# A change to a kernel

A Trainium2 kernel in raw Bass. Each change is traced through the code before it is run; then its result is given, and at the end why.

## The inputs

From the reference program:

~~~python
kernel_name = 'mk_recurrent_d1_jaxref_r8_b64d6f'
~~~

The reference program's inputs, by name, type and shape:

~~~text
L0_attn_hidden_states: float32 [4, 512, 256]
L0_attn_W_qkv: float32 [256, 8192]
L0_attn_W_z: float32 [256, 4096]
L0_attn_W_b: float32 [256, 32]
L0_attn_W_a: float32 [256, 32]
L0_attn_conv_w: float32 [8192, 4]
L0_attn_dt_bias: float32 [32]
L0_attn_A_log: float32 [32]
L0_attn_norm_w: float32 [128]
L0_attn_W_out: float32 [4096, 256]
L0_ffn_W_router: float32 [8, 256]
L0_ffn_W_sgate: float32 [1, 256]
L0_ffn_Ws_gate_up: float32 [256, 1408]
L0_ffn_Ws_down: float32 [704, 256]
L0_ffn_We_gate_up: float32 [8, 256, 352]
L0_ffn_We_down: float32 [8, 176, 256]
~~~

## The kernel

This version passes the check below. Parts that the changes do not touch are left out, as marked.

~~~python
from contextlib import ExitStack
import numpy as np
import concourse.bass as bass
from concourse import mybir
F32 = mybir.dt.float32
ALU = mybir.AluOpType
ACT = mybir.ActivationFunctionType
AX = mybir.AxisListType
P = 128
BASE = 4
BATCH, T, D = 4, 512, 256
KT = D // P
NV, NK, KC = 32, 16, 4
REP = NV // NK
C = 128
NC_ = T // C
TILES = BATCH * NC_
U = REP * NC_
STEPS = NK * BATCH
UNITS = STEPS * U
E, I_MOE, I_SH = 8, 176, 704
F = E * I_MOE + I_SH
FT = -(-F // P)
# ... lines 24 to 35 stand in the diff
    def merge(s):
        return ((rq // s) % 2 == 0) & (cq // s == rq // s + 1)
    parts = [r == c, r <= c, r > c, np.ones((P, P), bool), rq == cq, merge(1) * -1.0]
    parts += [merge(s) for s in LEVELS]
    parts += [np.broadcast_to(np.arange(E) - E, (P, E))]
    return np.ascontiguousarray(np.concatenate([np.asarray(x, np.float32) for x in parts], 1))
IDENT, UPTO, AFTER, ONES = (P * k for k in range(4))
IDQ, MERGE1 = 4 * P, 4 * P + Q
# ... lines 44 to 50 stand in the diff
            return ctx.enter_context(nc.sbuf_tensor(name, shape, dt))
        def sem(name):
            return ctx.enter_context(nc.semaphore(name))
# ... lines 54 to 63 left out
        a_b = sb("a_b", [P, UNITS])
        a_a = sb("a_a", [P, UNITS])
        routed = sb("routed", [P, TILES, E + 1])
        dtb = sb("dtb", [P, UNITS])
        a_exp = sb("a_exp", [P, UNITS])
        absu = sb("absu", [P, UNITS])
        em = sb("em", [P, UNITS])
        den = sb("den", [P, UNITS])
# ... lines 72 to 77 stand in the diff
        hot1 = sb("hot1", [P, TILES, E])
        hot2 = sb("hot2", [P, TILES, E])
        comb = sb("comb", [P, TILES, E + 1])
# ... lines 81 to 93 stand in the diff
        @block.sync
        def _(sp):
            for b in range(BATCH):
                sp.dma_start(xs[:, b * NC_:(b + 1) * NC_, :],
                             x[b].rearrange("(c p) d -> p c d", p=P)).then_inc(loaded, 16)
            sp.dma_start(cst[:, :], keep["cst_dram"]).then_inc(w_loaded, 16)
            sp.dma_start(ws[:, :, :], small_w).then_inc(w_loaded, 16)
            sp.dma_start(dtb[:, :], decay_rows[0:1, :].partition_broadcast(P)).then_inc(w_loaded, 16)
            sp.dma_start(a_exp[:, :], decay_rows[1:2, :].partition_broadcast(P)).then_inc(w_loaded, 16)
# ... lines 103 to 109 stand in the diff
            def link(ins):
                chain[0] += 1
                ins.then_inc(vec, 1)
                dve.wait_ge(vec, chain[0])
            dve.wait_ge(loaded, BATCH * 16)
            with dve.Fori(0, TILES) as t:
                nc.vector.bn_stats(stats[:, bass.ds(t, 1), :], xs[:, bass.ds(t, 1), :]).then_inc(small_out, 1)
# ... lines 117 to 152 left out
            nc.vector.tensor_tensor(a_a[:, :], a_a[:, :], dtb[:, :], ALU.add).then_inc(u_ready, 1)
            link(nc.vector.tensor_reduce(top[:, :], routed[:, :, 0:E], AX.X, ALU.max))
            nc.vector.tensor_tensor(pr[:, :, :], routed[:, :, 0:E],
                                    top[:, :].unsqueeze(2).to_broadcast([P, TILES, E]), ALU.subtract).then_inc(logit_ready, 1)
            dve.wait_ge(e_ready, 1)
            link(nc.vector.tensor_scalar(den[:, :], em[:, :], 2.0, None, ALU.add))
            link(nc.vector.reciprocal(den[:, :], den[:, :]))
            link(nc.vector.tensor_tensor(em[:, :], em[:, :], den[:, :], ALU.mult))
            link(nc.vector.tensor_tensor(sq[:, :], em[:, :], em[:, :], ALU.mult))
            link(nc.vector.tensor_scalar(ser[:, :], sq[:, :], 1.0 / 17, None, ALU.mult))
            for odd in (15, 13, 11, 9, 7, 5, 3):
                link(nc.vector.scalar_tensor_tensor(ser[:, :], ser[:, :], 1.0 / odd, sq[:, :], ALU.add, ALU.mult))
            link(nc.vector.scalar_tensor_tensor(ser[:, :], ser[:, :], 1.0, em[:, :], ALU.add, ALU.mult))
            link(nc.vector.tensor_scalar(ser[:, :], ser[:, :], 2.0, None, ALU.mult))
# ... lines 167 to 173 stand in the diff
            link(nc.vector.tensor_tensor(pr[:, :, :], pr[:, :, :], top[:, :].unsqueeze(2).to_broadcast([P, TILES, E]), ALU.mult))
            iota = cst[:, IOTA:IOTA + E].unsqueeze(1).to_broadcast([P, TILES, E])
            def pick(hot, src):
                link(nc.vector.tensor_reduce(top[:, :], src[:, :, :], AX.X, ALU.max))
                topb = top[:, :].unsqueeze(2).to_broadcast([P, TILES, E])
                link(nc.vector.tensor_tensor(hit[:, :, :], src[:, :, :], topb, ALU.is_equal))
                link(nc.vector.tensor_tensor(hit[:, :, :], hit[:, :, :], iota, ALU.mult))
                link(nc.vector.tensor_reduce(top[:, :], hit[:, :, :], AX.X, ALU.min))
                link(nc.vector.tensor_tensor(hot[:, :, :], iota, topb, ALU.is_equal))
            pick(hot1, pr)
            link(nc.vector.scalar_tensor_tensor(hot2[:, :, :], hot1[:, :, :], -2.0, pr[:, :, :], ALU.mult, ALU.add))
            link(nc.vector.tensor_copy(comb[:, :, 0:E], hot2[:, :, :]))
            pick(hot2, comb[:, :, 0:E])
# ... lines 187 to 192 stand in the diff
        @block.gpsimd
        def _(pool):
# ... lines 195 to 197 left out
        def _(act):
            act.sem_inc(xt_kept, BASE)
            with act.Fori(0, BATCH) as b:
                for c in range(NC_):
                    k = c % 2
                    act.wait_ge(xnt_ps, b * NC_ + c + 1 + BASE)
                    act.wait_ge(small_ps, b * NC_ + max(c - 1, 0) + BASE)
                    nc.scalar.activation(xt[:, k, :], ps_t[k][:, 0:D], ACT.Copy).then_inc(xt_ready, 1)
                    nc.scalar.activation(xnT[:, :, bass.ds((b * NC_ + c) * P, P)],
                                         ps_t[k][:, 0:D].rearrange("p (k t) -> p k t", k=KT), ACT.Copy).then_inc(xt_kept, 1)
            act.wait_ge(small_out, 4 * TILES)
            act.wait_ge(w_loaded, 64)
            def units(ap):
                return ap.rearrange("p (s u) -> p s u", u=U)
            nc.scalar.activation(prep[:, 0:STEPS, BETA * U:(BETA + 1) * U], units(a_b[:, :]), ACT.Sigmoid).then_inc(act_s, 1)
            nc.scalar.activation(comb[:, :, E:E + 1], routed[:, :, E:E + 1], ACT.Sigmoid).then_inc(sg_ready, 1)
            act.wait_ge(u_ready, 1)
            nc.scalar.activation(absu[:, :], a_a[:, :], ACT.Abs).then_inc(act_s, 1)
            act.wait_ge(act_s, 2)
            nc.scalar.activation(em[:, :], absu[:, :], ACT.Exp, scale=-1.0).then_inc(e_ready, 1)
# ... lines 218 to 229 stand in the diff
            nc.scalar.activation(combT[0:rest, 1, :], ps_s[1][0:rest, 0:P], ACT.Copy).then_inc(comb_out, 1)
        @block.tensor
        def _(pe):
            ident = cst[:, IDENT:IDENT + P]
            pe.sem_inc(xnt_ps, BASE)
            pe.sem_inc(small_ps, BASE)
            pe.wait_ge(w_loaded, 64)
            with pe.Fori(0, BATCH) as b:
                def transpose_tile(c):
                    k = c % 2
                    pe.wait_ge(xn_ready, b * NC_ + c + 1)
                    pe.wait_ge(xt_kept, b * NC_ + max(c - 1, 0) + BASE)
# ... lines 242 to 253 left out
                for c in range(NC_):
                    if c < NC_ - 1:
# ... lines 256 to 263 stand in the diff
            rest = TILES * (E + 1) - P
            nc.tensor.transpose(ps_s[0][:, 0:P], flat[:, 0:P], ident)
            nc.tensor.transpose(ps_s[1][0:rest, 0:P], flat[:, P:P + rest], ident).then_inc(comb_ps, 1)
def ffn_block(nc, wg_dram, wu_dram, wd_dram, keep, comb_rows):
    xnT, gate = keep["xnT"], keep["gate"]
    spans = []
    for j in range(FT):
        at = j * P
        while at < (j + 1) * P:
# ... lines 273 to 275 left out
            at = end
    GROUPS = ((0, 1), (1, 4), (4, 9), (9, FT))
    comb_v = comb_rows.rearrange("(t e) c -> t e c", e=E + 1)
    with ExitStack() as ctx:
        def sb(name, shape, dt=F32):
            return ctx.enter_context(nc.sbuf_tensor(name, shape, dt))
        def sem(name):
            return ctx.enter_context(nc.semaphore(name))
# ... lines 284 to 287 left out
        scale = sb("scale", [P, FT, T])
        silu_g = sb("silu_g", [P, 2, T])
        ps_g = [ctx.enter_context(nc.psum_tensor(f"fps_g{k}", [P, 512], F32)) for k in range(2)]
        ps_u = [ctx.enter_context(nc.psum_tensor(f"fps_u{k}", [P, 512], F32)) for k in range(2)]
        ps_o = [ctx.enter_context(nc.psum_tensor(f"fps_o{k}", [P, 512], F32)) for k in range(2)]
        w_in, wd_in, scale_in = [sem(f"ffn_w_in{k}") for k in range(len(GROUPS))], sem("wd_in"), sem("scale_in")
# ... lines 294 to 297 left out
        def _(sp):
            for k, (j0, j1) in enumerate(GROUPS):
                cols = slice(j0 * P, j1 * P)
# ... lines 301 to 304 left out
        def _(pool):
            with pool.Fori(0, BATCH) as b:
                pool.wait_ge(hid_done, b * FT + BASE)
                for j, p0, p1, e in spans:
                    src = comb_v[bass.ds(b * NC_, NC_), e, :].unsqueeze(0).to_broadcast([p1 - p0, NC_, P])
# ... lines 310 to 340 left out
        def _(pe):
            pe.sem_inc(o_ps, BASE)
            with pe.Fori(0, BATCH) as b:
                for j in range(FT):
                    for k, (j0, _) in enumerate(GROUPS):
                        if j == j0:
                            pe.wait_ge(w_in[k], 32)
                    pe.wait_ge(silu_done, b * FT + max(j - 1, 0) + BASE)
                    pe.wait_ge(prod_done, b * FT + max(j - 1, 0) + BASE)
                    for w, ps, done in ((wg, ps_g, g_ps), (wu, ps_u, u_ps)):
                        for m in range(KT):
                            last = nc.tensor.matmul(ps[j % 2][:, :], w[:, m, j * P:(j + 1) * P],
                                                    xnT[:, m, bass.ds(b * T, T)], start=(m == 0), stop=(m == KT - 1))
                        last.then_inc(done, 1)
                pe.wait_ge(wd_in, 16)
                for c in range(NC_):
                    pe.wait_ge(gate_done, b * NC_ + max(c - 1, 0) + BASE)
                    if c == 0:
                        pe.wait_ge(hid_done, b * FT + FT + BASE)
                    for j in range(FT):
# ... lines 361 to 367 stand in the diff
            return ctx.enter_context(nc.sbuf_tensor(name, shape, dt))
        def sem(name):
            return ctx.enter_context(nc.semaphore(name))
        acc = sb("acc", [P, TILES, D])
        w_in = sb("w_in", [P, KT * 4 * P + 4 * KC])
        w_z = sb("w_z", [P, KT, REP * P])
        w_out = sb("w_out", [P, REP, D])
        w_outn = sb("w_outn", [P, REP, D])
        norm_w = sb("norm_w", [P, 1])
        cols = [sb(f"cols{k}", [P, KINDS * U]) for k in range(BATCH)]
        eps8 = sb("eps8", [P, U])
        mhalf8 = sb("mhalf8", [P, U])
# ... lines 380 to 386 stand in the diff
        mixed = sb("mixed", [P, 2, T])
        q_sq, k_sq = sb("q_sq", [P, NC_]), sb("k_sq", [P, NC_])
# ... lines 389 to 397 left out
        scores = [sb(f"scores{k}", [P, U, C]) for k in range(2)]
# ... lines 399 to 420 left out
        ps = [ctx.enter_context(nc.psum_tensor(f"rps{k}", [P, 512], F32)) for k in range(8)]
        TRI, SCAN, OUT = 0, 6, 7
        ORDER = (1, 0, 2, 3)
# ... lines 424 to 435 stand in the diff
            sem(s) for s in ("z_ps", "ks_ps", "qs_ps", "u_ps", "s_ps", "o_ps", "gT_ps", "out_ps"))
        decay_done, conv0_done, mixed_done, ksq_done, qsq_done, v_done = (
            sem(s) for s in ("decay_done", "conv0_done", "mixed_done", "ksq_done", "qsq_done", "v_done"))
        wq_done, w32_done, w64_done = (sem(s) for s in ("wq_done", "w32_done", "w64_done"))
        z_done, fs_done, upd_done, osq_done, gT_done, wout_done = (
            sem(s) for s in ("z_done", "fs_done", "upd_done", "osq_done", "gT_done", "wout_done"))
        tap_done, b_done, m_done, kw_done, beta_done = (
# ... lines 443 to 456 stand in the diff
        @block.sync
        def _(sp):
            sp.dma_start(norm_w[:, :], norm_dram).then_inc(norm_in, 16)
            sp.dma_start(w_in[:, :], w_in_dram[0]).then_inc(win_in, 16)
# ... lines 461 to 466 stand in the diff
                    p = b % 2
                    n = counts(i, b)
                    def after(signal, value):
                        sp.wait_ge(signal, sp.snap(value))
                        sp.sem_inc(passed, 1)
                    step = sp.snap(i * BATCH + (b + 1))
                    after(upd_done, n(4))
# ... lines 474 to 481 stand in the diff
                    after(b_done, n(2) + 2)
                    for rows in BLOCKS:
                        sp.dma_start(bq[rows, :, :], bmat[rows, :, rows]).then_inc(diag_in, 16)
                    if b == BATCH - 1:
                        after(proj_ps, n(4) + 4)
                        after(tap_done, n(12) + 12)
                        head = sp.snap(i + 1)
                        sp.dma_start(w_in[:, :], w_in_dram[bass.ds(head, 1)].rearrange("o p n -> (o p) n")).then_inc(win_in, 16)
                    if b == 0:
                        after(z_ps, n(2) + 2)
                        sp.dma_start(w_z[:, :, :], w_z_dram[bass.ds(i, 1)].rearrange("o p k n -> (o p) k n")).then_inc(wz_in, 16)
                    after(xqT_done, n(XT) + XT)
                    for rows in BLOCKS[:2]:
# ... lines 495 to 502 stand in the diff
            sp.wait_ge(final, BATCH)
            for b in range(BATCH):
                sp.dma_start(out[b].rearrange("(c p) d -> p c d", p=P), acc[:, b * NC_:(b + 1) * NC_, :]).then_inc(stored, 16)
            sp.wait_ge(stored, 16 * BATCH)
        @block.tensor
        def _(pe):
            ident = cst[:, IDENT:IDENT + P]
            def scan_parts(r, n):
# ... lines 511 to 529 left out
                def attend(c):
                    pe.wait_ge(upd_done, n(4) + c + 1)
                    if c < NC_ - 1:
                        for g in range(REP):
                            last = nc.tensor.matmul(ps[SCAN][:, (REP + g) * P:(REP + g + 1) * P], kw[r][:, g * NC_ + c, :],
# ... lines 535 to 541 stand in the diff
                        last = nc.tensor.matmul(ps[OUT][:, g * P:(g + 1) * P], scores[r][:, g * NC_ + c, :],
                                                upd[:, g * P:(g + 1) * P], start=True, stop=True)
                    last.then_inc(o_ps, 1)
# ... lines 545 to 552 left out
            def project_out(n, c, loads):
                if c == 0:
                    pe.wait_ge(gT_done, n(2) + 2)
                    pe.wait_ge(wout_done, loads)
# ... lines 557 to 578 left out
            def join_x(n):
                pe.wait_ge(w32_done, n(1) + 1)
                pe.sem_inc(pe_passed, 1)
                for u in range(U):
                    at = slice((U + u) * Q, (U + u + 1) * Q)
# ... lines 584 to 586 left out
                last.then_inc(x32_ps, 1)
            def halves_w(n):
                pe.wait_ge(x32_done, n(3) + 1)
                pe.wait_ge(full_in, n(96))
                pe.wait_ge(z_done, n(2))
                pe.sem_inc(pe_passed, 1)
# ... lines 593 to 595 left out
                last.then_inc(w64_ps, 1)
            def halves_x(n, r):
                pe.wait_ge(w64_done, n(1) + 1)
                pe.wait_ge(x32_done, n(3) + 3)
                pe.sem_inc(pe_passed, 1)
                for u in range(U):
# ... lines 602 to 617 stand in the diff
                    n = counts(i, b)
                    read_state, solve, attend = scan_parts(r, n)
                    def project(j):
                        if j == 1:
# ... lines 622 to 628 stand in the diff
                            pe.wait_ge(x64_done, n(1) + 1)
                        for m in range(KT):
                            last = nc.tensor.matmul(ps[PROJ_BANK[j]][:, :], w_in[:, m * 4 * P + j * P:m * 4 * P + (j + 1) * P],
                                                    xnT[:, m, b * T:(b + 1) * T], start=(m == 0), stop=(m == KT - 1))
                        last.then_inc(proj_ps, 1)
                    def by_token(j):
# ... lines 635 to 641 left out
                        if j == 3:
                            pe.wait_ge(m_done, n(2) + 2)
                        src = qkT[p][:, j, :] if j < 2 else mixed[:, j - 2, :]
                        for c in range(NC_):
                            last = nc.tensor.transpose(ps[TOK_BANK[j]][:, c * C:(c + 1) * C], src[:, c * C:(c + 1) * C], ident)
                        last.then_inc((q_ps, k_ps, v_ps, v_ps)[j], 1)
# ... lines 648 to 654 stand in the diff
                        for c in range(NC_):
                            cs = slice(c * C, (c + 1) * C)
                            last = nc.tensor.matmul(ps[(QK_BANK, KK_BANK)[j]][:, cs], qkT[p][:, 1, cs], qkT[p][:, j, cs], start=True, stop=True)
                        last.then_inc((qk_ps, kk_ps)[j], 1)
                    def merge_w(lv):
                        pe.wait_ge(bqs_done, n(NL) + lv + 1)
# ... lines 661 to 663 left out
                        pe.sem_inc(pe_passed, 1)
# ... lines 665 to 668 left out
                        last.then_inc(wq_ps, 1)
# ... lines 670 to 677 left out
                    loads = i + (1 if b < 2 else 2)
# ... lines 679 to 723 left out
                    project_z(tb, 3)
                    by_token(3)
# ... lines 726 to 736 stand in the diff
            join_w(n)
            join_x(n)
            halves_w(n)
# ... lines 740 to 746 stand in the diff
                project_z(BATCH - 1, c)
                if c == 1:
# ... lines 749 to 767 left out
        def _(act):
            def col(k, kind, u):
                return cols[k][:, kind * U + u:kind * U + u + 1]
            def scan_parts(k, n):
# ... lines 772 to 775 left out
                def take_state_part(c):
                    act.wait_ge(qs_ps, n(3) + c)
                    act.wait_ge(o_done, n(4) + c)
                    for g in range(REP):
                        nc.scalar.activation(from_state[:, g * P:(g + 1) * P], ps[OUT][:, (REP + g) * P:(REP + g + 1) * P], ACT.Copy,
                                             scale=col(k, GAM, g * NC_ + c)).then_inc(fs_done, 1)
# ... lines 782 to 792 left out
            def take_transposes(n, g):
                act.wait_ge(out_ps, n(2))
                act.wait_ge(gT_ps, n(2) + g + 1)
                nc.scalar.activation(gatedT[:, g, :], ps[GT_BANK[g]][:, :], ACT.Copy).then_inc(gT_done, 1)
# ... lines 797 to 801 left out
            def take_join(n):
                act.wait_ge(w32_ps, n(1) + 1)
                act.wait_ge(xq_ps, n(NL))
                nc.scalar.activation(wq[:, :, :], ps[TRI][:, 0:U * Q].rearrange("p (u t) -> p u t", u=U), ACT.Copy,
                                     scale=-1.0).then_inc(w32_done, 1)
            def take_halves(n):
                act.wait_ge(w64_ps, n(1) + 1)
# ... lines 809 to 819 stand in the diff
            for s in (decay_done, conv0_done, mixed_done, ksq_done, qsq_done, v_done, wq_done, w32_done, w64_done,
                      z_done, fs_done, upd_done, osq_done, gT_done):
                act.sem_inc(s, BASE)
# ... lines 823 to 830 stand in the diff
                    n = counts(i, b)
                    take_updates, take_state_part, squares = scan_parts((b - 1) % BATCH, n)
                    def first_tap(j):
                        act.wait_ge(proj_ps, n(4) + ORDER.index(j) + 1)
                        act.wait_ge(mixed_done, n(4))
                        act.wait_ge(ksq_done, n(1))
                        act.wait_ge(qsq_done, n(1))
                        nc.scalar.activation(conv[:, j, :], ps[PROJ_BANK[j]][:, :], ACT.Copy,
                                             scale=w_in[:, KT * 4 * P + j * KC + KC - 1:KT * 4 * P + (j + 1) * KC]).then_inc(conv0_done, 1)
                    def silu(j):
# ... lines 841 to 844 left out
                        else:
                            act.wait_ge(v_ps, n(2))
                            dst = mixed[:, j - 2, :]
                        nc.scalar.activation(dst, conv[:, j, :], ACT.Silu).then_inc(mixed_done, 1)
                    def squares_by_token(j):
# ... lines 850 to 856 left out
                        sums, done = ((q_sq, qsq_done), (k_sq, ksq_done))[j]
# ... lines 858 to 861 left out
                    def take_v(j):
# ... lines 863 to 865 left out
                        for c in range(NC_):
                            last = nc.scalar.activation(v[p][:, j * NC_ + c, :], ps[TOK_BANK[2 + j]][:, c * C:(c + 1) * C], ACT.Copy,
                                                        scale=k_norm[:, c:c + 1])
                        last.then_inc(v_done, 1)
                    def take_merge(lv):
# ... lines 871 to 873 left out
                        nc.scalar.activation(wq[:, :, :], ps[TRI][:, 0:U * Q].rearrange("p (u t) -> p u t", u=U), ACT.Copy,
                                             scale=-1.0).then_inc(wq_done, 1)
# ... lines 876 to 906 left out
                    gate_z(n, 1)
                    take_updates(3)
# ... lines 909 to 916 stand in the diff
            take_halves(n)
            take_transposes(n, 0)
# ... lines 919 to 929 left out
        def _(dve):
            def col(k, kind, u):
                return cols[k][:, kind * U + u:kind * U + u + 1]
# ... lines 933 to 972 left out
            def add_out(n, tb, h):
                dve.wait_ge(out_ps, n(2) + h + 1)
                at = slice(tb * NC_ + 2 * h, tb * NC_ + 2 * h + 2)
# ... lines 976 to 1000 left out
            with dve.Fori(0, NK) as i:
                for b in range(BATCH):
# ... lines 1003 to 1031 left out
                    def b_of_head(g):
                        us = slice(g * NC_, (g + 1) * NC_)
# ... lines 1034 to 1037 left out
                    def scores_of_head(g):
                        us = slice(g * NC_, (g + 1) * NC_)
                        dve.wait_ge(qk_ps, n(1) + 1)
                        nc.vector.tensor_tensor(scores[p][:, us, :], chunks(ps[QK_BANK][:, :]), decay_b[:, us, :], ALU.mult).then_inc(m_done, 1)
                    def decayed_k(g):
                        us = slice(g * NC_, (g + 1) * NC_)
# ... lines 1044 to 1108 left out
            for b in range(BATCH):
                at = slice(b * NC_, (b + 1) * NC_)
                nc.vector.tensor_tensor(acc[:, at, :], acc[:, at, :], gate[:, at, :], ALU.mult).then_inc(acc_done, 1)
            dve.wait_ge(x_in, 16 * BATCH)
            dve.wait_ge(acc_done, n(2) + 2 + BATCH)
            for b in range(BATCH):
                row = acc[:, b * NC_:(b + 1) * NC_, :].rearrange("p c d -> p (c d)")
                nc.vector.tensor_tensor(row, row, x_back[b], ALU.add).then_inc(final, 1)
        @block.gpsimd
        def _(pool):
            def output_norms(n, r):
                pool.wait_ge(osq_done, n(4) + 4)
                pool.wait_ge(gated_done, n(8) + 8)
                nc.gpsimd.tensor_tensor(o_t[:, :], o_sq[:, :], q_mean2[r][:, :], ALU.mult).then_inc(o_pow, 1)
                pool.wait_ge(o_pow, n(4) + 1)
                nc.gpsimd.tensor_tensor(o_t[:, :], o_t[:, :], eps8[:, :], ALU.add).then_inc(o_pow, 1)
                pool.wait_ge(o_pow, n(4) + 2)
# ... lines 1126 to 1144 stand in the diff
                    n = counts(i, b)
                    def two_heads(small):
                        return small[:, :].unsqueeze(1).to_broadcast([P, REP, NC_])
                    def by_head(row):
                        return row.rearrange("p (g c) -> p g c", g=REP)
                    def decays_by_beta(g):
                        us = slice(g * NC_, (g + 1) * NC_)
                        pool.wait_ge(beta_done, n(4) + 3)
                        pool.wait_ge(decay_done, n(2) + g + 1)
                        pool.wait_ge(m_done, n(2))
                        nc.gpsimd.tensor_tensor(decay_b[:, us, :], decay[:, us, :],
                                                beta_k2[:, us].unsqueeze(2).to_broadcast([P, NC_, C]), ALU.mult).then_inc(db_done, 1)
                    def k_norms():
                        pool.wait_ge(beta_done, n(4) + 1)
                        pool.wait_ge(v_done, n(2))
                        nc.gpsimd.tensor_tensor(k_norm[:, :], k_t[:, :], half4[:, :], ALU.pow).then_inc(k_pow, 1)
                        pool.sem_inc(k_pow, 1)
                    def q_norms():
# ... lines 1163 to 1169 left out
                        nc.gpsimd.tensor_tensor(q_t[:, :], q_rinv[:, :], q_rinv[:, :], ALU.mult).then_inc(q_pow, 1)
                        pool.wait_ge(q_pow, n(5) + 4)
                        nc.gpsimd.tensor_tensor(by_head(q_mean2[p][:, :]), two_heads(q_t), by_head(inv128[:, :]),
                                                ALU.mult).then_inc(q_pow, 1)
# ... lines 1174 to 1176 left out
                    def pairs():
                        pool.wait_ge(diag_in, i * (64 * BATCH) + 64 * (b + 1))
                        pool.wait_ge(x32_ps, n(1) + 1)
                        pool.wait_ge(w64_ps, n(1) + 1)
                        masked(bq1, MERGE1).then_inc(x0_done, 1)
                        pool.wait_ge(x0_done, n(2) + 1)
                        nc.gpsimd.tensor_tensor(xq[:, :, :], bq1[:, :, :], cst[:, IDQ:IDQ + Q].unsqueeze(1).to_broadcast([P, U, Q]),
                                                ALU.add).then_inc(x0_done, 1)
                    def mask_level(lv):
# ... lines 1186 to 1199 stand in the diff
                    mask_level(2)
# ... lines 1201 to 1207 stand in the diff
_INS = ["x", "small_w", "decay_rows", "consts", "ffn_gate", "ffn_up", "ffn_down", "w_in", "w_z", "w_out", "norm_w"]
def program(nc, a, out):
    with ExitStack() as ctx:
        def sb(name, shape):
            return ctx.enter_context(nc.sbuf_tensor(name, shape, F32))
        keep = {
            "cst": sb("cst", [P, NCONST]),
            "xnT": sb("xnT", [P, KT, BATCH * T]),
            "gate": sb("gate", [P, TILES, D]),
# ... lines 1217 to 1226 stand in the diff
    x = {k: np.asarray(v_) for k, v_ in inputs.items()}
    def rows(w):
# ... lines 1229 to 1231 left out
    def by_unit(row):
        return np.broadcast_to(row.reshape(NK, 1, REP, 1), (NK, BATCH, REP, NC_)).reshape(UNITS)
# ... lines 1234 to 1237 left out
    w_in = np.concatenate(heads, 2).reshape(KT, P, NK, 4 * P).transpose(2, 1, 0, 3).reshape(NK, P, KT * 4 * P)
# ... lines 1239 to 1268 left out
~~~

## The check

Each version is built for the chip and then run in the instruction-level simulator with its race detector on. The run must end, and the outputs must be finite and agree with the reference within bounds. A version can fail by a data race, a semaphore race, a deadlock, NaN or inf, wrong values, a read of memory that it has not written, or a refusal by the build. The simulator fills memory that was never written with NaN and refuses most reads of bytes that still belong to an earlier tile.

## Change 1, to the kernel above

~~~diff
--- before.py
+++ after.py
@@ -24,12 +24,14 @@
 NSMALL = 2 * NV + E + 1
 LN_EPS, L2_EPS, RMS_EPS = 1e-5, 1e-6, 1e-6
 LOG_DECAY_MIN = -110.0
+ROUND = 1.5 * 2.0 ** 23
+MASKED = -30000.0
 Q = P // 4
 H = P // 2
 LEVELS = (2, 4, 8, 16)
 NL = len(LEVELS)
-BETA, GAM, NGAM, WSUF, GAMC, LOGD = range(6)
-KINDS = 6
+BETA, GAM, NGAM, WSUF, GAMC, NHI, NLO = range(7)
+KINDS = 7
 def constants():
     r, c = np.arange(P)[:, None], np.arange(P)[None, :]
     rq, cq = r % Q, np.arange(Q)[None, :]
@@ -44,7 +46,7 @@
 MERGE2 = MERGE1 + Q
 IOTA = MERGE2 + NL * Q
 NCONST = IOTA + E
-def prepare_block(nc, x, small_w, decay_rows, keep, comb_rows):
+def prepare_block(nc, x, small_w, decay_rows, keep, g_rows, comb_rows):
     cst, xnT, prep = keep["cst"], keep["xnT"], keep["prep"]
     with ExitStack() as ctx:
         def sb(name, shape, dt=F32):
@@ -72,6 +74,12 @@
         sq = sb("sq", [P, UNITS])
         ser = sb("ser", [P, UNITS])
         g = sb("g", [P, UNITS])
+        g_hi = sb("g_hi", [P, UNITS])
+        g_lo = sb("g_lo", [P, UNITS])
+        sum_hi = sb("sum_hi", [P, UNITS])
+        sum_lo = sb("sum_lo", [P, UNITS])
+        sum_g = sb("sum_g", [P, UNITS])
+        rows = sb("rows", [P, 2, UNITS])
         top = sb("top", [P, TILES])
         pr = sb("pr", [P, TILES, E])
         hit = sb("hit", [P, TILES, E])
@@ -81,13 +89,14 @@
         combT = sb("combT", [P, 2, P])
         ps_t = [ctx.enter_context(nc.psum_tensor(f"ps_t{k}", [P, 512], F32)) for k in range(2)]
         ps_s = [ctx.enter_context(nc.psum_tensor(f"ps_s{k}", [P, 512], F32)) for k in range(2)]
-        ps_g = [ctx.enter_context(nc.psum_tensor(f"ps_g{k}", [P, 512], F32)) for k in range(3)]
+        ps_g = [ctx.enter_context(nc.psum_tensor(f"ps_g{k}", [P, 512], F32)) for k in range(4)]
         loaded, w_loaded = sem("x_loaded"), sem("w_loaded")
         vec, act_s, pow_done = sem("vec_chain"), sem("act_chain"), sem("pow_done")
         var_ready, stored = sem("var_ready"), sem("rows_stored")
         xn_ready, xnt_ps, xt_ready, xt_kept = sem("xn_ready"), sem("xnT_ps"), sem("xt_ready"), sem("xnT_kept")
         small_ps, small_out = sem("small_ps"), sem("small_out")
-        u_ready, e_ready, g_ready, sums_ps, gam_ready = sem("u_ready"), sem("e_ready"), sem("g_ready"), sem("sums_ps"), sem("gam_ready")
+        u_ready, e_ready, g_ready, sums_ps, sums_out = sem("u_ready"), sem("e_ready"), sem("g_ready"), sem("sums_ps"), sem("sums_out")
+        sumg_ready, rows_ps, rows_out, gam_ready = sem("sumg_ready"), sem("rows_ps"), sem("rows_out"), sem("gam_ready")
         logit_ready, prob_exp, sg_ready = sem("logit_ready"), sem("prob_exp"), sem("sg_ready")
         comb_ready, comb_ps, comb_out = sem("comb_ready"), sem("comb_ps"), sem("comb_out")
         block = ctx.enter_context(nc.Block())
@@ -103,7 +112,12 @@
             sp.wait_ge(comb_out, 2)
             sp.dma_start(comb_rows[0:P, :], combT[:, 0, :]).then_inc(stored, 16)
             sp.dma_start(comb_rows[P:TILES * (E + 1), :], combT[0:TILES * (E + 1) - P, 1, :]).then_inc(stored, 16)
-            sp.wait_ge(stored, 2 * 16)
+            sp.wait_ge(rows_out, 2)
+            for k in range(2):
+                sp.dma_start(g_rows[k][0:UNITS * C].rearrange("(q u t) -> u q t", q=4, u=P),
+                             rows[:, k, :].rearrange("u (q t) -> u q t", q=4)).then_inc(stored, 16)
+                sp.dma_start(g_rows[k][UNITS * C:(UNITS + U) * C].rearrange("(u t) -> u t", u=U), rows[0:U, k, 0:C]).then_inc(stored, 16)
+            sp.wait_ge(stored, 6 * 16)
         @block.vector
         def _(dve):
             chain = [0]
@@ -167,7 +181,9 @@
             link(nc.vector.scalar_tensor_tensor(ser[:, :], a_a[:, :], 0.0, ser[:, :], ALU.max, ALU.add))
             dve.wait_ge(e_ready, 2)
             link(nc.vector.scalar_tensor_tensor(g[:, :], ser[:, :], -1.0, a_exp[:, :], ALU.mult, ALU.mult))
-            nc.vector.tensor_scalar(g[:, :], g[:, :], LOG_DECAY_MIN, None, ALU.max).then_inc(g_ready, 1)
+            link(nc.vector.tensor_scalar(g[:, :], g[:, :], LOG_DECAY_MIN, None, ALU.max))
+            link(nc.vector.tensor_scalar(g_hi[:, :], g[:, :], ROUND, -ROUND, ALU.add, ALU.add))
+            nc.vector.tensor_tensor(g_lo[:, :], g[:, :], g_hi[:, :], ALU.subtract).then_inc(g_ready, 1)
             dve.wait_ge(prob_exp, 1)
             link(nc.vector.tensor_reduce(top[:, :], pr[:, :, :], AX.X, ALU.add))
             link(nc.vector.reciprocal(top[:, :], top[:, :]))
@@ -187,6 +203,8 @@
             link(nc.vector.tensor_tensor(hot1[:, :, :], hot1[:, :, :], hot2[:, :, :], ALU.add))
             nc.vector.tensor_tensor(comb[:, :, 0:E], hot1[:, :, :], pr[:, :, :], ALU.mult).then_inc(comb_ready, 1)
             link(nc.vector.memset(prep[:, STEPS:STEPS + 1, :], 0.0))
+            dve.wait_ge(sums_out, 2)
+            nc.vector.tensor_tensor(sum_g[:, :], sum_hi[:, :], sum_lo[:, :], ALU.add).then_inc(sumg_ready, 1)
             dve.wait_ge(gam_ready, 1)
             link(nc.vector.tensor_scalar(prep[:, 0:STEPS, NGAM * U:(NGAM + 1) * U], prep[:, 0:STEPS, GAM * U:(GAM + 1) * U],
                                          -1.0, None, ALU.mult))
@@ -218,12 +236,19 @@
             nc.scalar.activation(a_exp[:, :], a_exp[:, :], ACT.Exp).then_inc(e_ready, 1)
             act.wait_ge(logit_ready, 1)
             nc.scalar.activation(pr[:, :, :], pr[:, :, :], ACT.Exp).then_inc(prob_exp, 1)
-            act.wait_ge(sums_ps, 1)
-            nc.scalar.activation(prep[:, 0:STEPS, GAM * U:(GAM + 1) * U], units(ps_g[0][:, :]), ACT.Exp).then_inc(gam_ready, 1)
-            act.wait_ge(sums_ps, 3)
-            nc.scalar.activation(prep[:, 0:STEPS, WSUF * U:(WSUF + 1) * U], units(ps_g[1][:, :]), ACT.Exp).then_inc(act_s, 1)
-            nc.scalar.activation(prep[:, 0:STEPS, GAMC * U:(GAMC + 1) * U], units(ps_g[2][:, :]), ACT.Exp).then_inc(act_s, 1)
-            nc.scalar.activation(prep[:, 0:STEPS, LOGD * U:(LOGD + 1) * U], units(g[:, :]), ACT.Copy).then_inc(act_s, 1)
+            act.wait_ge(sums_ps, 4)
+            nc.scalar.activation(sum_hi[:, :], ps_g[0][:, :], ACT.Copy).then_inc(sums_out, 1)
+            nc.scalar.activation(sum_lo[:, :], ps_g[1][:, :], ACT.Copy).then_inc(sums_out, 1)
+            nc.scalar.activation(prep[:, 0:STEPS, WSUF * U:(WSUF + 1) * U], units(ps_g[2][:, :]), ACT.Exp).then_inc(act_s, 1)
+            nc.scalar.activation(prep[:, 0:STEPS, GAMC * U:(GAMC + 1) * U], units(ps_g[3][:, :]), ACT.Exp).then_inc(act_s, 1)
+            act.wait_ge(sumg_ready, 1)
+            nc.scalar.activation(prep[:, 0:STEPS, GAM * U:(GAM + 1) * U], units(sum_g[:, :]), ACT.Exp).then_inc(gam_ready, 1)
+            act.wait_ge(sums_out, 2)
+            for kind, src in ((NHI, sum_hi), (NLO, sum_lo)):
+                nc.scalar.activation(prep[:, 0:STEPS, kind * U:(kind + 1) * U], units(src[:, :]), ACT.Copy, scale=-1.0).then_inc(act_s, 1)
+            act.wait_ge(rows_ps, 2)
+            for k in range(2):
+                nc.scalar.activation(rows[:, k, :], ps_t[k][:, :], ACT.Copy).then_inc(rows_out, 1)
             act.wait_ge(comb_ps, 1)
             nc.scalar.activation(combT[:, 0, :], ps_s[0][:, 0:P], ACT.Copy).then_inc(comb_out, 1)
             rest = TILES * (E + 1) - P
@@ -256,8 +281,13 @@
                         transpose_tile(c + 1)
                     project_small(c)
             pe.wait_ge(g_ready, 1)
-            for k, at in enumerate((UPTO, AFTER, ONES)):
-                nc.tensor.matmul(ps_g[k][:, :], cst[:, at:at + P], g[:, :], start=True, stop=True).then_inc(sums_ps, 1)
+            for k, (at, src) in enumerate(((UPTO, g_hi), (UPTO, g_lo), (AFTER, g), (ONES, g))):
+                nc.tensor.matmul(ps_g[k][:, :], cst[:, at:at + P], src[:, :], start=True, stop=True).then_inc(sums_ps, 1)
+            pe.wait_ge(sums_out, 2)
+            for k, src in enumerate((sum_hi, sum_lo)):
+                for q in range(UNITS // P):
+                    last = nc.tensor.transpose(ps_t[k][:, q * P:(q + 1) * P], src[:, q * P:(q + 1) * P], ident)
+                last.then_inc(rows_ps, 1)
             pe.wait_ge(comb_ready, 1)
             pe.wait_ge(sg_ready, 1)
             flat = comb[:, :, :].rearrange("p t e -> p (t e)")
@@ -361,7 +391,7 @@
                         last = nc.tensor.matmul(ps_o[c % 2][:, 0:D], hid[:, j, c * P:(c + 1) * P], wd[:, j, :],
                                                 start=(j == 0), stop=(j == FT - 1))
                     last.then_inc(o_ps, 1)
-def recurrent_block(nc, x, w_in_dram, w_z_dram, w_out_dram, norm_dram, keep, out):
+def recurrent_block(nc, x, w_in_dram, w_z_dram, w_out_dram, norm_dram, keep, g_rows, out):
     cst, xnT, prep, gate = keep["cst"], keep["xnT"], keep["prep"], keep["gate"]
     with ExitStack() as ctx:
         def sb(name, shape, dt=F32):
@@ -380,7 +410,8 @@
         half4 = sb("half4", [P, NC_])
         scale8 = sb("scale8", [P, U])
         inv128 = sb("inv128", [P, U])
-        gmat = sb("gmat", [P, U, C])
+        sums_row = sb("sums_row", [P, 2, U, C])
+        log_d = sb("log_d", [P, U, C])
         decay = sb("decay", [P, U, C])
         decay_b = sb("decay_b", [P, U, C])
         conv = sb("conv", [P, 4, T])
@@ -424,12 +455,12 @@
         PROJ_BANK = (2, 1, 1, 5)
         TOK_BANK = (1, 3, 4, 2)
         KK_BANK, QK_BANK, HALF_BANK = 4, 2, 5
-        GT_BANK, OUT_BANK, Z_BANK, D_BANK = (0, 2), (3, 1), (5, 3), (4, 2)
-        cols_in, win_in, wz_in, wout_in, norm_in, diag_in, full_in = (
-            sem(s) for s in ("cols_in", "win_in", "wz_in", "wout_in", "norm_in", "diag_in", "full_in"))
+        GT_BANK, OUT_BANK, Z_BANK = (0, 2), (3, 1), (5, 3)
+        rows_in, cols_in, win_in, wz_in, wout_in, norm_in, diag_in, full_in = (
+            sem(s) for s in ("rows_in", "cols_in", "win_in", "wz_in", "wout_in", "norm_in", "diag_in", "full_in"))
         init, passed, pe_passed, pool_passed = sem("init"), sem("passed"), sem("pe_passed"), sem("pool_passed")
-        proj_ps, q_ps, k_ps, v_ps, kk_ps, qk_ps, d_ps = (
-            sem(s) for s in ("proj_ps", "q_ps", "k_ps", "v_ps", "kk_ps", "qk_ps", "d_ps"))
+        proj_ps, q_ps, k_ps, v_ps, kk_ps, qk_ps = (
+            sem(s) for s in ("proj_ps", "q_ps", "k_ps", "v_ps", "kk_ps", "qk_ps"))
         wq_ps, xq_ps, w32_ps, x32_ps, w64_ps, x64_ps = (
             sem(s) for s in ("wq_ps", "xq_ps", "w32_ps", "x32_ps", "w64_ps", "x64_ps"))
         z_ps, ks_ps, qs_ps, u_ps, s_ps, o_ps, gT_ps, out_ps = (
@@ -443,14 +474,14 @@
             sem(s) for s in ("tap_done", "b_done", "m_done", "kw_done", "beta_done"))
         xq_done, xqT_done, x32_done, x64_done = (sem(s) for s in ("xq_done", "xqT_done", "x32_done", "x64_done"))
         r_done, st_done, o_done, gated_done, acc_done = (sem(s) for s in ("r_done", "st_done", "o_done", "gated_done", "acc_done"))
-        g_done, k_pow, q_pow, db_done, x0_done, bqs_done, hide_done, o_pow = (
-            sem(s) for s in ("g_done", "k_pow", "q_pow", "db_done", "x0_done", "bqs_done", "hide_done", "o_pow"))
+        g_done, k_pow, q_pow, db_done, x0_done, bqs_done, o_pow = (
+            sem(s) for s in ("g_done", "k_pow", "q_pow", "db_done", "x0_done", "bqs_done", "o_pow"))
         x_in, stored, final = sem("x_in"), sem("stored"), sem("final")
         XT = NL + 1
         BLOCKS = tuple(slice(k * Q, (k + 1) * Q) for k in range(P // Q))
         conv_flat = conv[:, :, :].rearrange("p a n -> p (a n)")
         x_back = [conv_flat[:, 0:NC_ * D], conv_flat[:, NC_ * D:2 * NC_ * D],
-                  mixed[:, :, :].rearrange("p a n -> p (a n)"), gmat[:, :, :].rearrange("p a n -> p (a n)")]
+                  mixed[:, :, :].rearrange("p a n -> p (a n)"), log_d[:, :, :].rearrange("p a n -> p (a n)")]
         block = ctx.enter_context(nc.Block())
         def counts(i, b):
             return lambda k: i * (k * BATCH) + k * b + BASE
@@ -461,6 +492,8 @@
             sp.dma_start(w_z[:, :, :], w_z_dram[0]).then_inc(wz_in, 16)
             sp.dma_start(w_out[:, :, :], w_out_dram[0]).then_inc(wout_in, 16)
             sp.dma_start(cols[0][:, :], prep[:, 0:1, :]).then_inc(cols_in, 16)
+            sp.dma_start(sums_row[:, :, :, :].rearrange("p k u t -> p k (u t)"),
+                         g_rows[:, 0:U * C].unsqueeze(0).to_broadcast([P, 2, U * C])).then_inc(rows_in, 16)
             sp.sem_inc(full_in, BASE)
             with sp.Fori(0, NK) as i:
                 for b in range(BATCH):
@@ -474,8 +507,11 @@
                     after(st_done, n(5))
                     after(fs_done, n(6))
                     after(kw_done, n(2))
-                    after(g_done, n(1) + 1)
+                    after(g_done, n(4) + 4)
                     sp.dma_start(cols[(b + 1) % BATCH][:, :], prep[:, bass.ds(step, 1), :]).then_inc(cols_in, 16)
+                    at = sp.snap(step * (U * C))
+                    sp.dma_start(sums_row[:, :, :, :].rearrange("p k u t -> p k (u t)"),
+                                 g_rows[:, bass.ds(at, U * C)].unsqueeze(0).to_broadcast([P, 2, U * C])).then_inc(rows_in, 16)
                     if b == 0:
                         after(wout_done, i + 1)
                         sp.dma_start(w_out[:, :, :], w_out_dram[bass.ds(i, 1)].rearrange("o p v n -> (o p) v n")).then_inc(wout_in, 16)
@@ -495,8 +531,8 @@
                         sp.dma_start(invT[rows, :, rows], xqT[rows, :, :]).then_inc(full_in, 16)
                     for rows in BLOCKS:
                         sp.dma_start(inv[p][rows, :, rows], xq[rows, :, :]).then_inc(full_in, 16)
-            for k, (used, count) in enumerate(((ksq_done, 1), (qsq_done, 1), (v_ps, 2), (d_ps, 2))):
-                sp.wait_ge(used, (STEPS + (used is d_ps)) * count + BASE)
+            for k, (used, count) in enumerate(((ksq_done, 1), (qsq_done, 1), (v_ps, 2), (decay_done, 2))):
+                sp.wait_ge(used, (STEPS + (used is decay_done)) * count + BASE)
                 sp.wait_ge(mixed_done, STEPS * 4 + BASE)
                 sp.dma_start(x_back[k].rearrange("p (c d) -> p c d", c=NC_),
                              x[k].rearrange("(c p) d -> p c d", p=P)).then_inc(x_in, 16)
@@ -535,7 +571,6 @@
                                                     upd[:, g * P:(g + 1) * P], start=True, stop=True)
                         last.then_inc(s_ps, 1)
                     pe.wait_ge(o_done, n(4) + c)
-                    pe.wait_ge(hide_done, n(1))
                     if c:
                         pe.wait_ge(fs_done, n(6) + 2 * c)
                     for g in range(REP):
@@ -602,16 +637,10 @@
                     last = nc.tensor.matmul(ps[HALF_BANK][0:H, u * H:(u + 1) * H], wh[H:P, u, :], inv[r][H:P, u, H:P],
                                             start=True, stop=True)
                 last.then_inc(x64_ps, 1)
-            def log_decay(value, g):
-                pe.wait_ge(g_done, value)
-                nc.tensor.matmul(ps[D_BANK[g]][:, :], cst[:, AFTER:AFTER + P], gmat[:, g * NC_:(g + 1) * NC_, :],
-                                 start=True, stop=True).then_inc(d_ps, 1)
-            for s in (proj_ps, q_ps, k_ps, v_ps, kk_ps, qk_ps, d_ps, wq_ps, xq_ps, w32_ps, x32_ps, w64_ps, x64_ps,
+            for s in (proj_ps, q_ps, k_ps, v_ps, kk_ps, qk_ps, wq_ps, xq_ps, w32_ps, x32_ps, w64_ps, x64_ps,
                       z_ps, ks_ps, qs_ps, u_ps, s_ps, o_ps, gT_ps, out_ps):
                 pe.sem_inc(s, BASE)
             pe.wait_ge(init, 5)
-            log_decay(BASE + 1, 0)
-            log_decay(BASE + 1, 1)
             with pe.Fori(0, NK) as i:
                 for b in range(BATCH):
                     p, r = b % 2, 1 - b % 2
@@ -622,7 +651,7 @@
                             pe.wait_ge(win_in, i * 16 + 16)
                             pe.wait_ge(acc_done, n(2))
                         if j == 0:
-                            pe.wait_ge(decay_done, n(2) + 2)
+                            pe.wait_ge(v_done, n(2))
                         if j == 2:
                             pe.wait_ge(tap_done, n(12) + 3)
                         if j == 3:
@@ -648,7 +677,7 @@
                     def k_products(j):
                         if j:
                             pe.wait_ge(mixed_done, n(4) + 1)
-                            pe.wait_ge(decay_done, n(2) + 2)
+                            pe.wait_ge(v_done, n(2))
                         else:
                             pe.wait_ge(mixed_done, n(4) + 2)
                             pe.wait_ge(gT_done, n(2) + 2)
@@ -726,11 +755,7 @@
                     solve(3)
                     merge_x(2)
                     attend(3)
-                    pe.wait_ge(v_done, n(2) + 1)
-                    log_decay(n(1) + 2, 0)
                     merge_w(3)
-                    pe.wait_ge(v_done, n(2) + 2)
-                    log_decay(n(1) + 2, 1)
                     merge_x(3)
             n = counts(NK, 0)
             read_state, solve, attend = scan_parts(1, n)
@@ -740,7 +765,7 @@
             pe.wait_ge(acc_done, n(2))
             gated_transpose(n, 0)
             halves_x(n, 1)
-            pe.wait_ge(decay_done, n(2) + 2)
+            pe.wait_ge(v_done, n(2))
             gated_transpose(n, 1)
             pe.wait_ge(x64_done, n(1) + 1)
             for c in range(NC_):
@@ -809,11 +834,13 @@
                 act.wait_ge(x64_ps, n(1))
                 nc.scalar.activation(wh[H:P, :, :], ps[HALF_BANK][H:P, :].rearrange("p (u t) -> p u t", u=U), ACT.Copy,
                                      scale=-1.0).then_inc(w64_done, 1)
-            def exp_decay(value, used, g):
-                act.wait_ge(d_ps, value)
+            def exp_decay(k, value, used, g):
+                act.wait_ge(g_done, value)
                 act.wait_ge(db_done, used)
-                nc.scalar.activation(decay[:, g * NC_:(g + 1) * NC_, :],
-                                     ps[D_BANK[g]][:, :].rearrange("p (c t) -> p c t", c=NC_), ACT.Exp).then_inc(decay_done, 1)
+                for c in range(NC_):
+                    u = g * NC_ + c
+                    last = nc.scalar.activation(decay[:, u, :], log_d[:, u, :], ACT.Exp, bias=col(k, NLO, u))
+                last.then_inc(decay_done, 1)
             def scale_out_weights(loads):
                 act.wait_ge(wout_in, loads * 16)
                 nc.scalar.activation(w_outn[:, :, :], w_out[:, :, :], ACT.Copy, scale=norm_w[:, 0:1]).then_inc(wout_done, 1)
@@ -823,8 +850,8 @@
             act.wait_ge(norm_in, 16)
             act.wait_ge(init, 5)
             scale_out_weights(1)
-            exp_decay(BASE + 1, BASE, 0)
-            exp_decay(BASE + 2, BASE, 1)
+            exp_decay(0, BASE + 4, BASE, 0)
+            exp_decay(0, BASE + 4, BASE, 1)
             with act.Fori(0, NK) as i:
                 for b in range(BATCH):
                     p, r = b % 2, 1 - b % 2
@@ -909,8 +936,8 @@
                     take_v(1)
                     squares(3)
                     take_merge(3)
-                    exp_decay(n(2) + 3, n(2) + 2, 0)
-                    exp_decay(n(2) + 4, n(2) + 2, 1)
+                    exp_decay((b + 1) % BATCH, n(4) + 8, n(2) + 2, 0)
+                    exp_decay((b + 1) % BATCH, n(4) + 8, n(2) + 2, 1)
             n = counts(NK, 0)
             take_updates, take_state_part, squares = scan_parts(BATCH - 1, n)
             take_join(n)
@@ -1126,19 +1153,27 @@
                 nc.gpsimd.tensor_tensor(o_n[:, :], o_t[:, :], mhalf8[:, :], ALU.pow).then_inc(o_pow, 1)
                 pool.wait_ge(o_pow, n(4) + 3)
                 nc.gpsimd.tensor_tensor(o_r[:, :], o_n[:, :], q_scale[r][:, :], ALU.mult).then_inc(o_pow, 1)
-            def log_decays(k, loads, used):
+            def log_decays(k, loads, used, done):
+                pool.wait_ge(rows_in, loads)
                 pool.wait_ge(cols_in, loads)
-                pool.wait_ge(d_ps, used)
+                pool.wait_ge(decay_done, used)
+                nc.gpsimd.tensor_tensor(log_d[:, :, :], sums_row[:, 0, :, :],
+                                        cols[k][:, NHI * U:(NHI + 1) * U].unsqueeze(2).to_broadcast([P, U, C]), ALU.add).then_inc(g_done, 1)
+                pool.wait_ge(g_done, done + 1)
                 pool.sem_inc(pool_passed, 1)
-                nc.gpsimd.affine_select(gmat[:, :, :], cols[k][:, LOGD * U:(LOGD + 1) * U].unsqueeze(2).to_broadcast([P, U, C]),
-                                        [[0, U], [1, C]], ALU.is_ge, 0.0, base=0, channel_multiplier=-1).then_inc(g_done, 1)
-            for s in (g_done, k_pow, q_pow, db_done, x0_done, bqs_done, hide_done, o_pow):
+                nc.gpsimd.affine_select(log_d[:, :, :], log_d[:, :, :], [[0, U], [1, C]], ALU.is_ge, MASKED,
+                                        base=0, channel_multiplier=-1).then_inc(g_done, 1)
+                pool.wait_ge(g_done, done + 2)
+                for g in range(REP):
+                    us = slice(g * NC_, (g + 1) * NC_)
+                    nc.gpsimd.tensor_tensor(log_d[:, us, :], log_d[:, us, :], sums_row[:, 1, us, :], ALU.add).then_inc(g_done, 1)
+            for s in (g_done, k_pow, q_pow, db_done, x0_done, bqs_done, o_pow):
                 pool.sem_inc(s, BASE)
             for t in (z, acc):
                 nc.gpsimd.memset(t[:, :, :], 0.0).then_inc(init, 1)
             pool.sem_inc(init, 1)
             pool.wait_ge(init, 5)
-            log_decays(0, 16, BASE)
+            log_decays(0, 16, BASE, BASE)
             with pool.Fori(0, NK) as i:
                 for b in range(BATCH):
                     p = b % 2
@@ -1186,14 +1221,7 @@
                         pool.wait_ge(wq_ps, n(NL) + max(lv - 1, 0))
                         pool.wait_ge(diag_in, i * (64 * BATCH) + 64 * (b + 1))
                         masked(bqs[lv % 2], MERGE2 + lv * Q).then_inc(bqs_done, 1)
-                    def hide_later():
-                        pool.wait_ge(m_done, n(2) + 2)
-                        pool.sem_inc(pool_passed, 1)
-                        nc.gpsimd.affine_select(scores[p][:, :, :], scores[p][:, :, :], [[0, U], [1, C]], ALU.is_ge, 0.0,
-                                                base=0, channel_multiplier=-1).then_inc(hide_done, 1)
-                    decays_by_beta(0)
-                    decays_by_beta(1)
-                    log_decays((b + 1) % BATCH, i * (16 * BATCH) + 16 * (b + 2), n(2) + 2)
+                    log_decays((b + 1) % BATCH, i * (16 * BATCH) + 16 * (b + 2), n(2) + 2, n(4) + 4)
                     pairs()
                     mask_level(0)
                     mask_level(1)
@@ -1201,7 +1229,6 @@
                     q_norms()
                     k_norms()
                     mask_level(3)
-                    hide_later()
                     output_norms(n, 1 - p)
             n = counts(NK, 0)
             output_norms(n, 1)
@@ -1217,10 +1244,11 @@
             "prep": sb("prep", [P, STEPS + 1, KINDS * U]),
             "cst_dram": a["consts"],
         }
+        g_rows = nc.dram_tensor("g_rows", [2, (UNITS + U) * C], F32).ap()
         comb_rows = nc.dram_tensor("comb_rows", [TILES * (E + 1), P], F32).ap()
-        prepare_block(nc, a["x"], a["small_w"], a["decay_rows"], keep, comb_rows)
+        prepare_block(nc, a["x"], a["small_w"], a["decay_rows"], keep, g_rows, comb_rows)
         ffn_block(nc, a["ffn_gate"], a["ffn_up"], a["ffn_down"], keep, comb_rows)
-        recurrent_block(nc, a["x"], a["w_in"], a["w_z"], a["w_out"], a["norm_w"], keep, out)
+        recurrent_block(nc, a["x"], a["w_in"], a["w_z"], a["w_out"], a["norm_w"], keep, g_rows, out)
 def kernel(**inputs):
     import concourse.bacc as bacc
     from concourse.bass_utils import run_bass_kernel_spmd
~~~

### Trace

**Step 1. The hunks in order.**
- Constants: ROUND and MASKED are added. LOGD is replaced by NHI and NLO, and KINDS goes from 6 to 7.
- `prepare_block` gains g_hi, g_lo, sum_hi, sum_lo, sum_g and rows, a fourth `ps_g` bank, and the semaphores sums_out, sumg_ready, rows_ps and rows_out.
- SP stores `rows` to DRAM `g_rows`, and its `stored` wait becomes 6*16.
- DVE splits g and adds the sums. ACT copies the sums and the transposed rows. PE does four sums and transposes into `ps_t`.
- `recurrent_block` replaces gmat with sums_row and log_d, removes d_ps, D_BANK and hide_done, and adds rows_in.
- SP loads sums_row each step, and waits on g_done with factor 4.
- PE loses `log_decay` and the hide_done wait. Some decay_done waits become v_done waits.
- ACT's `exp_decay` reads log_d with bias NLO.
- Pool's `log_decays` becomes four instructions. `hide_later` goes, and the loop's call list changes.
- `program` creates g_rows.

**Step 2. Prepare: split and sums.** `tensor_scalar(g_hi, g, ROUND, -ROUND, ADD, ADD)` rounds to integers; g is at least -110, so hi is exact and lo is g - hi. Both precede g_ready: g and g_hi are linked, and g_lo carries the increment PE waits on. PE fills `ps_g[0..3]` and raises sums_ps to 4, and ACT waits for 4. PSUM holds 2+2+4 = 8 banks, exactly the eight that exist. Legal.

**Step 3. Prepare: rows.** Do the transposes into `ps_t[k]` overwrite data ACT still needs? PE waits `sums_out` 2, and ACT's copies that raise it are queued behind its last reads of `ps_t`; the Trainium skill's PSUM page says the ScalarE queue is strict FIFO. Transposed, unit q*128+u sits at partition u, free q*128+t, and the store view `(q u t) -> u q t` puts it at unit*C + t. UNITS is 512, so q runs 0..3. The tail gets U*C more elements, for step 64. SP waits rows_out 2, then stores 2+4 DMAs = 96 = 6*16. The layout closes.

**Step 4. g_done counts.** Pool adds BASE = 4. The call before the loop does add (5), affine_select (6), two adds (8). Its inner waits are `done + 1` = 5 and `done + 2` = 6 with done = BASE. ACT waits BASE + 4 = 8. At i=0, b=0 SP waits `n(4) + 4` = 8. The loop call has done = n(4)+4 = 8, ends at 12, and ACT waits `n(4) + 8` = 12. At b=3, n(4)=16, the call runs 20 to 24. At the last trip, i=15, b=3, n(4) = 240+12+4 = 256, ending at 264. All four agree.

**Step 5. Loads for log_decays.** `loads` is 16 before the loop, and SP's two initial DMAs raise cols_in and rows_in to 16. In trip b=0 the pool waits 32, which is the step-1 load. sums_row is overwritten only after g_done 8, when all four reads of it have finished. So that buffer is protected.

**Step 6. log_d reuse.** The pool waits `decay_done` >= n(2)+2 = 6 at b=0 before overwriting log_d. The two initial `exp_decay` calls raise decay_done from 4 to 6, each on its last of four activations. This wait is satisfied.

**Step 7. Who still raises db_done?** `exp_decay` keeps `act.wait_ge(db_done, used)`. Before the loop, used = BASE = 4, met by the pool's `sem_inc(s, BASE)`. In the loop the call is `exp_decay((b + 1) % BATCH, n(4) + 8, n(2) + 2, 0)`, so at i=0, b=0 used = 6. The only printed increment beyond the base is in `decays_by_beta`, `.then_inc(db_done, 1)`, on the write to `decay_b`.

Where is that function called? The hunk at 1186 removes these lines:

`decays_by_beta(0)`
`decays_by_beta(1)`

and adds back only `log_decays(...)`. Could the calls have moved? Old lines 1186 to 1207 can all be accounted for: fourteen lines in one hunk, `mask_level(2)` at 1200, and seven lines in the next. The new loop body runs log_decays, pairs, mask_level(0), (1), (2), q_norms, k_norms, mask_level(3), output_norms. No printed line calls `decays_by_beta`; its definition remains, unused. The omitted parts of the pool block lie within or between the definitions before these calls.

**Step 8. Consequence on ACT and DVE.** db_done stays at 4. At i=0, b=0 ACT reaches the wait for 6 and never passes it. Its queue stops there, so decay_done stays at 6, and the pool's next `log_decays`, at b=1, waits `decay_done` >= n(2)+2 = 8. `take_updates` and the rest of trip b=1 stop too, so PE, SP and the final store starve.

On DVE, `scores_of_head` still reads `decay_b[:, us, :]` and nothing now writes it. Would that read come first, as unwritten memory? Its printed wait is only `qk_ps`. The wait covering decay_b must lie in omitted lines (1034 to 1037, or the loop order). In the kernel that passed, decay_b's writes were announced by db_done alone, so some DVE wait on db_done is the natural guard. That wait would also block at 4, earlier than ACT's. Not shown, so the order of these two stays open; ACT's hang is certain if execution gets that far.

**Step 9. Remaining places.** Removing `hide_later` is matched by the removed hide_done wait in `attend`; masking now comes from -30000 in log_d, whose exp is 0. D_BANK and d_ps have no printed use left; x_back[3] is log_d, guarded by decay_done at (64+1)*2+4. That final wait also needs the loop to finish. SBUF growth in the recurrent block is 8 KiB for sums_row, plus 2080 bytes for prep and 128 for cols; the total cannot be formed from the printed lines.

**Step 10. Weighing.** The new arithmetic, layout and counts agree. The decisive fault is the dropped pair of calls: db_done never reaches 6, so ACT waits for ever in the first trip, and any DVE guard on db_done waits as well. A read of unwritten decay_b is the lesser alternative, only if DVE has no guard. The forecast is a hang.

Verdict before the run: it deadlocks (chance of passing: 3 in 100).

### Result

The version deadlocked.

~~~text
DeadlockException: Deadlock detected!
simulate(): machine quiescent with 5 timeline(s) still parked — deadlock:
  The program has branches, so an instruction said to be still to come may never run.
  Core 0: DVE is stuck at I-4814 (EventSemaphore, just before kernel.py:1064): db_done (Sem205) is 4 and must be >= 5. Everything found on this core that adds to it has run; PL I-5554 (EventSemaphore) is the last in program order.
  Core 0: SP is stuck at I-1272 (EventSemaphore, just before kernel.py:520): b_done (Sem189) is 4 and must be >= 6. DVE I-4815 (TensorTensor, kernel.py:1064) would add 1, but comes 1 instruction after I-4814, where DVE is stuck; 7 more instructions would add to it.
  Core 0: ACT is stuck at I-3969 (EventSemaphore, just before kernel.py:800): u_ps (Sem168) is 5 and must be >= 6. PE I-1632 (Matmult, kernel.py:563) adds 1 on each pass of its loop, and PE is stuck in that loop at I-1673; 19 more instructions would add to it.
  Core 0: PL is stuck at I-6031 (FusedRegOps, just before kernel.py:1210): diag_in (Sem147) is 0 and must be >= 64. SP I-1273 (DMACopy, kernel.py:520) would add 16, but comes 1 instruction after I-1272, where SP is stuck; 15 more instructions would add to it.
  Core 0: PE is stuck at I-1673 (EventSemaphore, just before kernel.py:551): st_done (Sem198) is 4 and must be >= 5. DVE I-4826 (TensorCopy, kernel.py:980) would add 1, but comes 4 instructions after I-4814, where DVE is stuck; 24 more instructions would add to it.
~~~

## Trying a fix

Step 7 found it: both `decays_by_beta` calls are gone, so db_done stays at BASE = 4. DVE, at >= 5, is the root wait, the guard step 8 expected; SP's b_done 4, PE's st_done 4, ACT's u_ps 5 and Pool's diag_in 0 follow from it.

~~~diff
--- before.py
+++ after.py
@@ -1222,4 +1222,6 @@
                         pool.wait_ge(diag_in, i * (64 * BATCH) + 64 * (b + 1))
                         masked(bqs[lv % 2], MERGE2 + lv * Q).then_inc(bqs_done, 1)
+                    decays_by_beta(0)
+                    decays_by_beta(1)
                     log_decays((b + 1) % BATCH, i * (16 * BATCH) + 16 * (b + 2), n(2) + 2, n(4) + 4)
                     pairs()
~~~

The two calls raise db_done from 4 to 6 in the first trip, which meets DVE's 5 and ACT's n(2) + 2, and they write decay_b again. They stand before log_decays as in the passing kernel and wait only on earlier decay_done, beta_done and m_done. No space is added. The g_done counts and the masking agree on paper but have not yet run through a whole loop, so a hidden race or wrong values remain the risk. Chance of passing: 86 in 100.

The patched version passed the check.

The run confirms that two `decays_by_beta` calls per trip let every trip end; the patched version was not run on a chip. The patch cures the fault: `decay_b` is written again, and the new `log_decays`, the row layout and the removal of `hide_later` all stay. It takes back only the removal of the two calls. Their wait for `beta_done` at n(4) + 3 counts increments of the same trip, which are raised in lines that are left out; only the run shows that it is met. Those hunks ran only together, so none is proven alone. The printed lines show no other place to mend.

## Why change 1 failed

A wait for a count that the remaining increments cannot reach is never met; the rule comes from the code and the message. Before the change, two calls in each trip wrote `decay_b` and raised `db_done` by two, which held back its readers and the next overwrite of `decay`. A chip would hang too, since the semaphore value is the same there; the Trainium skill's hang page lists an unsatisfiable semaphore wait as a usual cause (not run).

The trace in hindsight. The trace reached the real cause; step 7 decided it, by finding the sole printed callers of `decays_by_beta` removed. Step 8's "At i=0, b=0 ACT reaches the wait for 6 and never passes it" is false: ACT stopped earlier, on `u_ps`. Step 10 repeats it with "so ACT waits for ever in the first trip" as the mechanism; the first missed wait is DVE's. Step 8's account of trip b=1 is false as well: Pool stops at b=0 on `diag_in` and never reaches the `log_decays` of b=1, and ACT and PE stop in trip b=0 too. Step 8 left open whether DVE guards `decay_b`, since those lines were left out; the run shows a DVE wait on `db_done`, and no unwritten read came first. Step 5's "all four reads of it" is a miscount: of the four `log_decays` instructions three read `sums_row`, since the `affine_select` reads only `log_d`; the wait for 8 still covers them. Step 3's "SP waits rows_out 2, then stores 2+4 DMAs" has the order wrong: the two stores of `combT` are issued before that wait and only the four stores of `rows` after it; the total of 96 holds. The `g_done` counts in step 4 recompute correctly, and the patched version passes with them.

To carry over. When a change reorders or removes calls in an engine's loop body, look for a helper that is still defined there but no longer called, and check that the remaining increments of each semaphore it raised still reach the count of every remaining wait.
